# Latent attention, quantised gated feed-forward and routed experts over four batches

A Trainium2 kernel in raw Bass, and a series of changes to it. Each change is traced through the code, then its result is given.

The kernel runs four phases: a low-rank latent projection with normalisation, causal attention over head pairs, a gated feed-forward on rounded 8-bit-range values, and eight routed experts. Each phase gives each engine it uses its own instruction stream, and the main loops over batches, head pairs or experts are `Fori` loops whose index enters the semaphore counts. Most products are taken by `split_matmul`, which multiplies high and low parts of each fp32 operand and accumulates three products in a PSUM bank; the scalar engine mostly writes the high part and the vector engine mostly subtracts to get the low part. Within a phase, all order between engines comes from explicit semaphores, with each wait naming the total number of increments expected by that batch, pass or turn. `Chain` does the same for dependent instructions within one engine.

## The inputs

The reference program's inputs, by name, type and shape:

~~~text
x: float32 [4, 512, 512]
fside_BxS2xS2_0: float32 [4, 512, 512]
ctx_1024: float32 [4, 512, 256]
L0_attn_q_a_w: float32 [384, 512]
L0_attn_q_a_ln_w: float32 [384]
L0_attn_q_b_w: float32 [3072, 384]
L0_attn_kv_a_w: float32 [192, 512]
L0_attn_kv_a_ln_w: float32 [128]
L0_attn_kv_b_w: float32 [4096, 128]
L0_attn_o_w: float32 [512, 2048]
L0_ffn_Wg: float32 [8, 512, 512]
L0_ffn_Wu: float32 [8, 512, 512]
L0_ffn_Wd: float32 [8, 512, 512]
L0_ffn_Wr: float32 [512, 8]
L0_ffn_temperature: float32 [1]
~~~

## The kernel

This version passes the check below. Parts that the changes do not touch are left out, as marked.

~~~python
from contextlib import ExitStack
import numpy as np
import concourse.bass as bass
from concourse import mybir
F32 = mybir.dt.float32
F32R = mybir.dt.float32r
BF16 = mybir.dt.bfloat16
ALU = mybir.AluOpType
ACT = mybir.ActivationFunctionType
AX_X = mybir.AxisListType.X
P = 128
B, S, D = 4, 512, 512
H, NOPE, ROPE, VD = 16, 128, 64, 128
QL, KL = 384, 128
QB = S // P
NT = B * QB
KD = D // P
KQ = QL // P
NP = H // 2
E, FF = 8, 512
KF = FF // P
INNER = 256
RMS_EPS, LN_EPS, Q_EPS, QMAX = 1e-6, 1e-5, 1e-6, 127.0
SCALE = float(NOPE + ROPE) ** -0.5
MASKED = -1e30
ROUND = 1.5 * 2.0 ** 23
SWAP = [(i + 16) % 32 for i in range(32)]
SEEN = [(q + 1) * P for q in range(QB)]
def past(engine, semaphore, count):
    if not (isinstance(count, int) and count == 0):
        engine.wait_ge(semaphore, count)
class Chain:
    def __init__(self, engine, semaphore, base=0):
        self.engine, self.semaphore, self.base, self.n = engine, semaphore, base, 0
    def link(self, instruction):
        self.n += 1
        instruction.then_inc(self.semaphore, 1)
        self.engine.wait_ge(self.semaphore, self.base + self.n)
class Space:
    def __init__(self, nc, stack):
        self.nc, self.stack = nc, stack
    def sb(self, name, shape, dtype=F32):
        return self.stack.enter_context(self.nc.sbuf_tensor(name, shape, dtype))
    def psum(self, name, shape, dtype=F32):
        return self.stack.enter_context(self.nc.psum_tensor(name, shape, dtype))
    def sem(self, name):
        return self.stack.enter_context(self.nc.semaphore(name))
    def banks(self, name, n):
        return [self.psum(f"{name}{i}", [P, 512]) for i in range(n)]
def split_matmul(nc, out, w_hi, w_lo, x_hi, x_lo, start, stop):
    nc.tensor.matmul(out, w_hi, x_hi, start=start, stop=False)
    nc.tensor.matmul(out, w_hi, x_lo, start=False, stop=False)
    return nc.tensor.matmul(out, w_lo, x_hi, start=False, stop=stop)
def latent_phase(nc, g, io):
    with ExitStack() as stack:
# ... lines 56 to 103 left out
        def _(sp):
            sp.dma_start(wa[:], io["w_a"].rearrange("(k p) n -> p k n", p=P)).then_inc(weights_in, 16)
            sp.dma_start(wr[:], io["w_kr"].rearrange("(k p) n -> p k n", p=P)).then_inc(weights_in, 16)
            xt_view = io["x_t"].rearrange("b (k p) n -> b p k n", p=P)
            sp.dma_start(x_t[:], xt_view[0]).then_inc(x_in, 16)
            for dst, name in ((g.ident, "ident"), (mask_in, "mask"), (g.cos, "cos"), (g.sin, "sin"), (g.ones, "ones")):
                sp.dma_start(dst[:], io[name]).then_inc(consts_in, 16)
            sp.dma_start(kv_gain[:], io["kv_ln"].partition_broadcast(P)).then_inc(consts_in, 16)
            sp.dma_start(g.q_gain[:], io["q_ln"]).then_inc(consts_in, 16)
            sp.dma_start(g.res[:], io["x"].rearrange("b (t p) n -> p (b t) n", p=P)).then_inc(consts_in, 16)
            with sp.Fori(1, B) as b:
                sp.wait_ge(x_split, b)
                sp.dma_start(x_t[:], xt_view[bass.ts(b, 1)].rearrange("b p k n -> (b p) k n")).then_inc(x_in, 16)
            sp.wait_ge(consts_in, 8 * 16)
        @block.scalar
        def _(act):
            act.wait_ge(weights_in, 32)
            nc.scalar.activation(wa_hi[:], wa[:], ACT.Copy).then_inc(w_split, 1)
            nc.scalar.activation(wr_hi[:], wr[:], ACT.Copy).then_inc(w_split, 1)
            with act.Fori(0, B) as b:
                act.wait_ge(x_in, (b + 1) * 16)
                nc.scalar.activation(x_hi[:], x_t[:], ACT.Copy).then_inc(x_split_hi, 1)
                for t in range(QB):
                    act.wait_ge(lat_mm, QB * b + t + 1)
                    nc.scalar.activation(junk[:, t, 0:QL], product[t][:, 0:QL], ACT.Square,
                                         accum_out=ssq[:, t, 0:1])
                    nc.scalar.activation(junk[:, t, QL:], product[t][:, QL:QL + KL], ACT.Square,
                                         accum_out=ssq[:, t, 1:2]).then_inc(squared, 1)
                act.wait_ge(mean_ready, b + 1)
                nc.scalar.activation(rms[:], ms[:], ACT.Sqrt).then_inc(root_ready, 1)
                for c in range(KQ + 1):
                    act.wait_ge(turn_mm, (KQ + 1) * b + c + 1)
                    bank = turned[c % 3]
                    dst = g.qn_hi[:, c, bass.ts(b, S)] if c < KQ else g.key_hi[:, bass.ts(b, S)]
                    nc.scalar.activation(dst, bank[:], ACT.Copy).then_inc(turn_hi, 1)
                act.wait_ge(rot_ready, b + 1)
                nc.scalar.activation(g.kr_hi[:, bass.ts(b, S)], rot[:], ACT.Copy).then_inc(rot_hi_ready, 1)
        @block.vector
        def _(dve):
            start = Chain(dve, dve_step)
            dve.wait_ge(w_split, 2)
            nc.vector.tensor_tensor(wa_lo[:], wa[:], wa_hi[:].bitcast(F32), ALU.subtract).then_inc(w_split, 1)
            nc.vector.tensor_tensor(wr_lo[:], wr[:], wr_hi[:].bitcast(F32), ALU.subtract).then_inc(w_split, 1)
            dve.wait_ge(consts_in, 8 * 16)
            nc.vector.tensor_copy(g.ident_b[:], g.ident[:])
            nc.vector.tensor_copy(g.mask[:], mask_in[:])
            start.link(nc.vector.tensor_scalar(g.q_gain[:], g.q_gain[:], SCALE, None, ALU.mult))
            STEPS = 7
            with dve.Fori(0, B) as b:
                chain = Chain(dve, dve_step, b * STEPS + 1)
                dve.wait_ge(x_split_hi, b + 1)
                nc.vector.tensor_tensor(x_lo[:], x_t[:], x_hi[:].bitcast(F32), ALU.subtract).then_inc(x_split, 1)
                dve.wait_ge(squared, QB * (b + 1))
                nc.vector.tensor_scalar(ms[:, :, 0], ssq[:, :, 0], 1.0 / QL, RMS_EPS, ALU.mult, ALU.add)
                chain.link(nc.vector.tensor_scalar(ms[:, :, 1], ssq[:, :, 1], 1.0 / KL, RMS_EPS, ALU.mult, ALU.add))
                chain.link(nc.vector.tensor_copy(nt[:], ms[:]))
                dve.sem_inc(mean_ready, 1)
                dve.wait_ge(root_ready, b + 1)
                chain.link(nc.vector.reciprocal(rstd[:], rms[:]))
                chain.link(nc.vector.tensor_tensor(nt[:], nt[:], rstd[:], ALU.mult))
                chain.link(nc.vector.tensor_tensor(nt[:], nt[:], rstd[:], ALU.mult))
                chain.link(nc.vector.tensor_scalar(nt[:], nt[:], -0.5, 1.5, ALU.mult, ALU.add))
                chain.link(nc.vector.tensor_tensor(rstd[:], rstd[:], nt[:], ALU.mult))
                assert chain.n == STEPS
                for t in range(QB):
                    nc.vector.tensor_scalar(latent[:, t, 0:QL], product[t][:, 0:QL], rstd[:, t, 0:1],
                                            None, ALU.mult)
                    nc.vector.scalar_tensor_tensor(latent[:, t, QL:], product[t][:, QL:], rstd[:, t, 1:2],
                                                   kv_gain[:], ALU.mult, ALU.mult).then_inc(normed, 1)
                dve.wait_ge(normed, QB * (b + 1))
                value = latent[:, :, QL:]
                nc.vector.tensor_copy(g.val_hi[:, bass.ts(b, QB), :], value).then_inc(values_done, 1)
                dve.wait_ge(values_done, 2 * b + 1)
                nc.vector.tensor_tensor(g.val_lo[:, bass.ts(b, QB), :], value,
                                        g.val_hi[:, bass.ts(b, QB), :].bitcast(F32),
                                        ALU.subtract).then_inc(values_done, 1)
                dve.wait_ge(rot_mm, b + 1)
                nc.vector.tensor_tensor(rot[:], rotary[:], g.cos[:], ALU.mult)
                nc.vector.stream_shuffle(rot_swapped[:], rotary[:], SWAP).then_inc(rot_read, 1)
                for c in range(KQ + 1):
                    dve.wait_ge(turn_hi, (KQ + 1) * b + c + 1)
                    bank = turned[c % 3]
                    hi, lo = ((x[:, c, bass.ts(b, S)] for x in (g.qn_hi, g.qn_lo)) if c < KQ
                              else (x[:, bass.ts(b, S)] for x in (g.key_hi, g.key_lo)))
                    nc.vector.tensor_tensor(lo, bank[:], hi.bitcast(F32), ALU.subtract).then_inc(turn_lo, 1)
                dve.wait_ge(rot_hi_ready, b + 1)
                nc.vector.tensor_tensor(g.kr_lo[:, bass.ts(b, S)], rot[:], g.kr_hi[:, bass.ts(b, S)].bitcast(F32),
                                        ALU.subtract).then_inc(rot_split, 1)
                dve.wait_ge(rot_split, b + 1)
        @block.gpsimd
        def _(pool):
            pool.wait_ge(consts_in, 8 * 16)
            with pool.Fori(0, B) as b:
                pool.wait_ge(rot_read, b + 1)
                nc.gpsimd.tensor_tensor(rot_swapped[:], rot_swapped[:], g.sin[:], ALU.mult).then_inc(pool_step, 1)
                pool.wait_ge(pool_step, b + 1)
                nc.gpsimd.tensor_tensor(rot[:], rot[:], rot_swapped[:], ALU.add).then_inc(rot_ready, 1)
        @block.tensor
        def _(pe):
            pe.wait_ge(w_split, 4)
            pe.wait_ge(consts_in, 8 * 16)
            with pe.Fori(0, B) as b:
                pe.wait_ge(x_split, b + 1)
                for t in range(QB):
                    for k in range(KD):
                        last = split_matmul(nc, product[t][:], x_hi[:, k, t * P:(t + 1) * P],
                                            x_lo[:, k, t * P:(t + 1) * P], wa_hi[:, k, :], wa_lo[:, k, :],
                                            k == 0, k == KD - 1)
                    last.then_inc(lat_mm, 1)
                for k in range(KD):
                    last = split_matmul(nc, rotary[:], wr_hi[:, k, :], wr_lo[:, k, :], x_hi[:, k, :],
                                        x_lo[:, k, :], k == 0, k == KD - 1)
                last.then_inc(rot_mm, 1)
                pe.wait_ge(normed, QB * (b + 1))
                for c in range(KQ + 1):
                    if c == 3:
                        pe.wait_ge(turn_lo, (KQ + 1) * b + 1)
                    for t in range(QB):
                        last = nc.tensor.transpose(turned[c % 3][:, t * P:(t + 1) * P],
                                                   latent[:, t, c * P:(c + 1) * P], g.ident[:])
                    last.then_inc(turn_mm, 1)
def attention_phase(nc, g, io):
    NS = 2 * B
    with ExitStack() as stack:
# ... lines 228 to 257 left out
        GROUPS = ((3,), (2, 0), (1,))
        NG = len(GROUPS)
        def score_at(q):
            bank, at = {3: (0, 0), 2: (1, 0), 0: (1, 3 * P), 1: (2, 0)}[q]
            return score[bank][:, at:at + SEEN[q]]
        def probs_at(h, q, start, size):
            at = sum(SEEN[:q]) + start
            return probs[:, h, at:at + size]
        def pt_at(x, k):
            at = sum(S - i * P for i in range(k))
            return x[:, at:at + S - k * P]
        def turned_at(k):
            bank, at = {0: (turned[0], 0), 1: (turned[1], 0), 3: (turned[1], 3 * P), 2: (score[2], 2 * P)}[k]
            return bank[:, at:at + S - k * P]
# ... lines 272 to 301 left out
        FRONT = 16
# ... lines 303 to 311 left out
        def front_index(s, last):
            return 4 + sum(len(front_uses(i, False)) for i in range(s))
        PROLOGUE = [("wq", 0), ("rope", 0), ("query", 0), ("wq", 1)]
        @block.sync
        def _(sp):
            wq_n = io["wq_nope"].rearrange("h d c -> d h c")
            wk_n = io["w_kv"][:, 0:NOPE, :].rearrange("h d c -> d h c")
            wv_n = io["w_kv"][:, NOPE:, :].rearrange("h d c -> d h c")
            wo_n = io["w_o_t"].rearrange("(h p) n -> p h n", p=P)
            wr_n = io["wq_rope_t"].rearrange("(k p) n -> p k n", p=P)
            def load_queries(p):
                sp.dma_start(raw_q[:], wq_n[:, bass.ts(p, 2), :]).then_inc(fold_in, 16)
                sp.dma_start(raw_k[:], wk_n[:, bass.ts(p, 2), :]).then_inc(fold_in, 16)
                sp.dma_start(raw_r[:], wr_n[:, :, bass.ts(p, P)]).then_inc(rope_in, 16)
            def load_outputs(p):
                sp.dma_start(raw_v[:], wv_n[:, bass.ts(p, 2), :]).then_inc(outw_in, 16)
                sp.dma_start(raw_o[:], wo_n[:, bass.ts(p, 2), :]).then_inc(outw_in, 16)
            load_queries(0)
            load_outputs(0)
            with sp.Fori(1, NP) as p:
                sp.wait_ge(wq_ready, 2 * p)
                sp.wait_ge(wr_ready, p)
                load_queries(p)
                sp.wait_ge(wo_ready, 2 * p)
                load_outputs(p)
# ... lines 337 to 342 left out
        def _(pe):
# ... lines 344 to 382 left out
            def scores(p, s):
                b, h = s // 2, s % 2
                pe.wait_ge(q_ready, NS * p + s + 1)
                pe.wait_ge(rope_ready, B * p + b + 1)
                past(pe, exp_done, NG * (NS * p + s))
                for q in [q for group in GROUPS for q in group]:
# ... lines 389 to 396 left out
                    if q != 2:
                        last.then_inc(score_mm, 1)
            def turn(j, s, parts, scored=0):
                h = s % 2
                if 0 in parts:
# ... lines 402 to 405 left out
                for k in parts:
# ... lines 407 to 409 left out
                    if k != 1:
                        last.then_inc(turn_mm, 1)
            def mix(j, s, n_out):
                b = s // 2
                past(pe, mix_ready, j)
                if n_out is not None:
                    pe.wait_ge(out_added, n_out)
                for i, (k, ready) in enumerate(((0, 1), (1, 2), (3, 2), (2, 3))):
                    pe.wait_ge(turn_lo, 3 * j + ready)
                    t = b * QB + k
                    last = split_matmul(nc, mixed[:, k * P:S], g.val_hi[:, t, :], g.val_lo[:, t, :],
                                        pt_at(pt_hi, k), pt_at(pt_lo, k), i == 0, i == QB - 1)
                last.then_inc(mix_mm, 1)
            def project(n, tiles):
                for t in tiles:
                    if t == 0:
                        pe.wait_ge(mix_ready, 2 * n + 2)
                        past(pe, out_added, QB * n)
                    bank = outp if t % 2 == 0 else mixed
                    if t >= 2:
                        pe.wait_ge(out_added, QB * n + t - 1)
                    for h in range(2):
                        last = split_matmul(nc, bank[:], mix_hi[:, h, t * P:(t + 1) * P],
                                            mix_lo[:, h, t * P:(t + 1) * P], wo_hi[:, h, :], wo_lo[:, h, :],
                                            h == 0, h == 1)
                    last.then_inc(out_mm, 1)
            def pair(p, first, last):
                for s in range(NS):
                    j = NS * p + s
                    back = not (first and s == 0)
                    uses = [place(p, *u) for u in front_uses(s, last)]
                    if s == 0:
# ... lines 442 to 480 left out
        def _(act):
            def front_one(kind, p, a, index):
                if kind == "outw":
                    act.wait_ge(front_mm, index + 1)
                    nc.scalar.activation(wo_hi[:, a, :], front[:], ACT.Copy).then_inc(outw_hi, 1)
                elif kind == "query":
                    act.wait_ge(front_mm, index + 1)
                    nc.scalar.activation(q_hi[:], front[:], ACT.Copy).then_inc(q_hi_ready, 1)
                elif kind == "rope":
                    act.wait_ge(rope_turned, B * p + a + 1)
                    nc.scalar.activation(qr[0:64, 0, :], rot[0:64, :], ACT.Copy)
                    nc.scalar.activation(qr[64:P, 1, :], rot[64:P, :], ACT.Copy).then_inc(rope_hi, 1)
            def softmax(j, h, first_two):
                if not first_two:
                    act.wait_ge(turn_mm, 3 * (j - 1))
                for i, group in enumerate(GROUPS):
                    act.wait_ge(max_ready, NG * j + i + 1)
                    for q in group:
                        last = nc.scalar.activation(probs_at(h, q, 0, SEEN[q]), score_at(q), ACT.Exp,
                                                    bias=neg_max[:, h, q:q + 1], accum_out=row_sum[:, h, q:q + 1])
                    last.then_inc(exp_done, 1)
            def turn(j, parts):
                for i in parts:
                    act.wait_ge(turn_mm, 3 * j + i + 1)
                    for k in ((0,), (1, 3), (2,))[i]:
                        last = nc.scalar.activation(pt_at(pt_hi, k), turned_at(k), ACT.Copy)
                    last.then_inc(turn_hi, 1)
            def mix(j, h):
                act.wait_ge(mix_mm, j + 1)
                nc.scalar.activation(mix_hi[:, h, :], mixed[:], ACT.Copy).then_inc(mix_hi_ready, 1)
            def pair(p, first, last):
                for s in range(NS):
                    j = NS * p + s
                    back = not (first and s == 0)
                    uses = front_uses(s, last)
                    index = FRONT * p + front_index(s, last)
                    softmax(j, s % 2, first and s < 2)
                    if back:
                        turn(j - 1, (0, 1))
                        if s % 2:
                            turn(j - 1, (2,))
                    for i, (kind, a) in enumerate(uses):
                        if kind in ("rope", "query"):
                            front_one(kind, p, a, index + i)
                    if back:
                        if s % 2 == 0:
                            turn(j - 1, (2,))
                        mix(j - 1, (s - 1) % 2)
                    for i, (kind, a) in enumerate(uses):
                        if kind == "outw":
                            front_one(kind, p, a, index + i)
            for i, (kind, a) in enumerate(PROLOGUE):
                front_one(kind, 0, a, i)
            over_pairs(act, pair)
            turn(NS * NP - 1, (0, 1, 2))
            mix(NS * NP - 1, 1)
        @block.vector
        def _(dve):
# ... lines 539 to 547 left out
            def front_one(kind, p, a, index):
                if kind == "wq":
                    dve.wait_ge(front_mm, index + 1)
                    src = front[:, 0:KQ * KL].rearrange("p (c n) -> p c n", c=KQ)
                    split_columns(wq_hi[:, a], wq_lo[:, a], src, 3 * p + (1 if a == 0 else 3), wq_ready)
                    if a == 0:
                        dve.wait_ge(rope_in, 16 * (p + 1))
                        split_columns(wr_hi, wr_lo, raw_r, 3 * p + 2, wr_ready)
                elif kind == "outw":
                    dve.wait_ge(outw_hi, 2 * p + a + 1)
                    nc.vector.tensor_tensor(wo_lo[:, a, :], front[:], wo_hi[:, a, :].bitcast(F32),
                                            ALU.subtract).then_inc(wo_ready, 1)
                elif kind == "rope":
                    dve.wait_ge(front_mm, index + 1)
                    past(dve, rope_ready, B * p + a)
                    nc.vector.tensor_tensor(rot[:], front[:], g.cos[:], ALU.mult)
                    nc.vector.stream_shuffle(rot_swapped[:], front[:], SWAP).then_inc(rope_read, 1)
                else:
                    dve.wait_ge(q_hi_ready, NS * p + a + 1)
                    nc.vector.tensor_tensor(q_lo[:], front[:], q_hi[:].bitcast(F32),
                                            ALU.subtract).then_inc(q_ready, 1)
            def maxima(j, h):
                for i, group in enumerate(GROUPS):
                    dve.wait_ge(score_mm, NG * j + i + 1)
# ... lines 572 to 574 left out
            def normalise(j, h):
# ... lines 576 to 581 left out
                last.then_inc(probs_ready, 1)
            def turn(j, parts):
                for i in parts:
                    dve.wait_ge(turn_hi, 3 * j + i + 1)
# ... lines 586 to 589 left out
            def mix(j, h):
                dve.wait_ge(mix_hi_ready, j + 1)
                nc.vector.tensor_tensor(mix_lo[:, h, :], mixed[:], mix_hi[:, h, :].bitcast(F32),
                                        ALU.subtract).then_inc(mix_ready, 1)
            def add(n, b, tiles):
                for t in tiles:
                    bank = outp if t % 2 == 0 else mixed
                    row = g.res[:, b * QB + t, :]
                    dve.wait_ge(out_mm, QB * n + t + 1)
                    nc.vector.tensor_tensor(row, bank[:], row, ALU.add).then_inc(out_added, 1)
            def pair(p, first, last):
                for s in range(NS):
# ... lines 602 to 642 left out
        @block.gpsimd
        def _(pool):
            def rope(n):
                pool.wait_ge(rope_read, n + 1)
                nc.gpsimd.tensor_tensor(rot_swapped[:], rot_swapped[:], g.sin[:], ALU.mult).then_inc(rope_swapped, 1)
                pool.wait_ge(rope_swapped, n + 1)
                nc.gpsimd.tensor_tensor(rot[:], rot[:], rot_swapped[:], ALU.add).then_inc(rope_turned, 1)
                pool.wait_ge(rope_hi, n + 1)
                nc.gpsimd.tensor_tensor(qr[64:P, 0, :], rot[0:64, :], qr[0:64, 0, :].bitcast(F32), ALU.subtract)
                nc.gpsimd.tensor_tensor(qr[0:64, 1, :], rot[64:P, :], qr[64:P, 1, :].bitcast(F32),
                                        ALU.subtract).then_inc(rope_ready, 1)
            with pool.Fori(0, B * NP) as n:
                rope(n)
# ... lines 656 to 676 left out
NORM_STEPS = 8
def quant_phase(nc, g, io):
    with ExitStack() as stack:
# ... lines 680 to 723 left out
        step_mm = m.sem("step_mm")
        step_read = m.sem("step_read")
        qout_mm = m.sem("qout_mm")
        qout_read = m.sem("qout_read")
        silu_done = m.sem("silu_done")
        batch_done = m.sem("batch_done")
        variance_ready = m.sem("variance_ready")
        nroot_ready = m.sem("nroot_ready")
        dve_step = m.sem("quant_dve_step")
        block = stack.enter_context(nc.Block())
        LINEARS = ((0, w1, KD), (1, w2, INNER // P))
        TURNS = 2 * sum(n for _, _, n in LINEARS)
        @block.sync
        def _(sp):
            def load(b):
                for w, name in ((w1, "w_gate_up"), (w2, "w_down")):
                    view = io[name].rearrange("b (t p) n -> b p t n", p=P)[bass.ts(b, 1)]
                    sp.dma_start(w[:], view.rearrange("b p t n -> (b p) t n")).then_inc(w_in, 16)
            load(0)
            with sp.Fori(1, B) as b:
                sp.wait_ge(batch_done, b)
                load(b)
        @block.scalar
        def _(act):
            act.wait_ge(variance_ready, 1)
            nc.scalar.activation(inv[:], newton[:], ACT.Sqrt).then_inc(nroot_ready, 1)
            with act.Fori(0, B) as b:
                for i, w, n in LINEARS:
                    act.wait_ge(ratio_ready, 2 * b + i + 1)
                    nc.scalar.activation(root[:, 0:n], ratio[:, 0:n], ACT.Sqrt).then_inc(qroot_ready, 1)
                    for side, data in ((0, xs), (1, ws)):
                        act.wait_ge(scaled, 4 * b + 2 * i + side + 1)
                        for t in range(QB):
                            row = data[:, t, 0:n * P]
                            last = nc.scalar.activation(row, row, ACT.Identity, bias=round_bias[:],
                                                        scale=per[:, side, t:t + 1])
                        last.then_inc(rounded, 1)
                    act.wait_ge(step_mm, 2 * b + i + 1)
                    nc.scalar.activation(wstep[:], step_bank[:], ACT.Copy).then_inc(step_read, 1)
                    for c in range(n):
                        act.wait_ge(qturn_mm, TURNS * b + (0, 2 * KD)[i] + c + 1)
                        nc.scalar.activation(xq_t[:, c, :], turned[0][:, 0:S], ACT.Copy).then_inc(qturn_read, 1)
                    if i == 0:
                        for t in range(QB):
                            act.wait_ge(qout_read, 2 * QB * b + t + 1)
                            nc.scalar.activation(gated[:, t, :], hidden[:, t, 0:INNER], ACT.Silu).then_inc(silu_done, 1)
                act.wait_ge(variance_ready, b + 2)
                nc.scalar.activation(inv[:, 0:QB], newton[:, 0:QB], ACT.Sqrt).then_inc(nroot_ready, 1)
        @block.vector
        def _(dve):
# ... lines 774 to 778 left out
            BATCH = 46
            with dve.Fori(0, B) as b:
                chain = Chain(dve, dve_step, start.n + b * BATCH)
                res = g.res[:, bass.ts(b, QB), :]
                for i, w, n in LINEARS:
                    x = res if i == 0 else gated[:]
                    width = n * P
                    dve.wait_ge(w_in, 32 * (b + 1))
                    for side, data in ((0, x), (1, w[:])):
                        nc.vector.tensor_reduce(amax[:, side, 0:width], data.rearrange("p t k -> p k t"), AX_X,
# ... lines 789 to 810 left out
                    for side, data, dst in ((0, x, xs), (1, w[:], ws)):
# ... lines 812 to 819 left out
                        chain.link(nc.vector.tensor_scalar(step[:, side, :], rowmax[:, side, :], 1.0 / QMAX, None,
                                                           ALU.mult))
                        nc.vector.reciprocal(per[:, side, :], step[:, side, :]).then_inc(scaled, 1)
                    dve.wait_ge(spread_mm, 2 * (2 * b + i) + 2)
                    for t in range(KD):
                        last = nc.vector.tensor_scalar(diag[:, 0, t, :], g.ident[:], step[:, 1, t:t + 1], None, ALU.mult)
                    last.then_inc(diag_ready, 1)
                    for side, data, dst in ((0, xs, xq), (1, ws, wq)):
                        dve.wait_ge(rounded, 4 * b + 2 * i + side + 1)
                        v = data[:, :, 0:width]
                        chain.link(nc.vector.tensor_scalar(v, v, ROUND - QMAX, ROUND + QMAX, ALU.max, ALU.min))
                        nc.vector.tensor_scalar(dst[:, :, 0:width], v, -ROUND, None, ALU.add).then_inc(quantised, 1)
                    for c in range(n):
                        dve.wait_ge(qturn_mm, TURNS * b + (0, 2 * KD)[i] + n + c + 1)
                        nc.vector.tensor_copy(wq_t[:, c, :], turned[1][:, 0:D]).then_inc(qturn_read, 1)
                    dve.wait_ge(step_read, 2 * b + i + 1)
                    for t in range(QB):
                        dve.wait_ge(qout_mm, 2 * QB * b + QB * i + t + 1)
                        nc.vector.scalar_tensor_tensor(hidden[:, t, :], out[:], step[:, 0, t:t + 1], wstep[:],
                                                       ALU.mult, ALU.mult).then_inc(qout_read, 1)
                    dve.wait_ge(qout_read, 2 * QB * b + QB * (i + 1))
                    if i == 0:
                        dve.wait_ge(silu_done, QB * (b + 1))
                        chain.link(nc.vector.tensor_tensor(gated[:], gated[:], hidden[:, :, INNER:], ALU.mult))
                    else:
                        chain.link(nc.vector.tensor_tensor(res, res, hidden[:], ALU.add))
                last = norm_rows(nc, dve, chain, g.carry, lambda t: g.res[:, bass.ds(b * QB + t, 1), :], QB, stats, mean_var,
                                 inv, newton, variance_ready, nroot_ready, b + 2)
                last.then_inc(batch_done, 1)
                assert chain.n == BATCH, chain.n
        @block.tensor
        def _(pe):
            with pe.Fori(0, B) as b:
                for i, w, n in LINEARS:
                    width = n * P
                    for side in range(2):
                        pe.wait_ge(amax_ready, 2 * (2 * b + i) + side + 1)
                        for k in range(n):
                            last = nc.tensor.transpose(top_bank[side][:, k * P:(k + 1) * P],
                                                       amax[:, side, k * P:(k + 1) * P], g.ident[:])
                        last.then_inc(top_mm, 1)
                    for side in range(2):
                        pe.wait_ge(diag_ready, 3 * (2 * b + i) + side + 1)
                        nc.tensor.matmul(spread[side][:, 0:width], g.ones[:], diag[:, side, 0:n, :],
                                         start=True, stop=True).then_inc(spread_mm, 1)
                    pe.wait_ge(diag_ready, 3 * (2 * b + i) + 3)
                    nc.tensor.matmul(step_bank[:], g.ones[:], diag[:, 0, :, :], start=True, stop=True).then_inc(step_mm, 1)
                    for side, data in ((0, xq), (1, wq)):
                        pe.wait_ge(quantised, 2 * (2 * b + i) + side + 1)
                        for c in range(n):
                            if (i, side, c) != (0, 0, 0):
                                pe.wait_ge(qturn_read, TURNS * b + (0, 2 * KD)[i] + side * n + c)
                            for t in range(QB):
                                last = nc.tensor.transpose(turned[side][:, t * P:(t + 1) * P],
                                                           data[:, t, c * P:(c + 1) * P], g.ident_b[:])
                            last.then_inc(qturn_mm, 1)
                    pe.wait_ge(qturn_read, TURNS * b + (0, 2 * KD)[i] + 2 * n)
                    for t in range(QB):
                        if (i, t) != (0, 0):
                            pe.wait_ge(qout_read, 2 * QB * b + QB * i + t)
                        for c in range(n):
                            last = nc.tensor.matmul(out[:], xq_t[:, c, t * P:(t + 1) * P], wq_t[:, c, :],
                                                    start=c == 0, stop=c == n - 1)
                        last.then_inc(qout_mm, 1)
def expert_phase(nc, g, io):
    lower, upper, centre = 0.5 - float(np.log(4.0 / 3.0)), 0.5, 1.0 / float(np.e)
    with ExitStack() as stack:
        m = Space(nc, stack)
        x_hi = m.sb("xt_hi", [P, KD, NT * P], F32R)
# ... lines 889 to 934 left out
        SPLITS = 2 * KF + 1
# ... lines 936 to 941 left out
        def _(sp):
            views = [io[k].rearrange("e (k p) n -> e p k n", p=P) for k in ("w_g", "w_u", "w_d")]
            sp.dma_start(wr[:], io["w_router"].rearrange("(k p) e -> p k e", p=P)).then_inc(router_in, 16)
            sp.dma_start(temp[:], io["temperature"].partition_broadcast(P)).then_inc(router_in, 16)
            for i in range(3):
                sp.dma_start(raw[i][:], views[i][0]).then_inc(w_in[i], 16)
            with sp.Fori(1, E) as e:
                sp.wait_ge(w_ready, SPLITS * e - 1)
                for i in range(2):
                    sp.dma_start(raw[i][:], views[i][bass.ts(e, 1)].rearrange("e p k n -> (e p) k n")).then_inc(w_in[i], 16)
                sp.wait_ge(w_ready, SPLITS * e)
                sp.dma_start(raw[2][:], views[2][bass.ts(e, 1)].rearrange("e p k n -> (e p) k n")).then_inc(w_in[2], 16)
            out = io["out"].rearrange("b (t p) n -> p (b t) n", p=P)
            for b in range(B):
                sp.wait_ge(normed, b + 1)
                sp.dma_start(out[:, b * QB:(b + 1) * QB, :], g.res[:, b * QB:(b + 1) * QB, :]).then_inc(out_done, 16)
            sp.wait_ge(out_done, 16 * B)
        @block.tensor
        def _(pe):
            for t in range(NT):
                bank = down[t % QB]
                if t >= QB:
                    pe.wait_ge(xturn_lo, t - QB + 1)
                for k in range(KD):
                    last = nc.tensor.transpose(bank[:, k * P:(k + 1) * P], g.res[:, t, k * P:(k + 1) * P], g.ident[:])
                last.then_inc(xturn_mm, 1)
            pe.wait_ge(router_in, 32)
            pe.wait_ge(h_ready, 2)
            for t in range(NT):
                pe.wait_ge(xturn_lo, t + 1)
                for k in range(KD):
                    tile = slice(t * P, (t + 1) * P)
                    last = split_matmul(nc, gate[0][:, t * E:(t + 1) * E], x_hi[:, k, tile], x_lo[:, k, tile],
                                        wr_hi[:, k, :], wr_lo[:, k, :], k == 0, k == KD - 1)
            last.then_inc(logit_mm, 1)
            pe.wait_ge(logit_scaled, 1)
            with pe.Fori(0, E) as e:
                for b in range(B):
                    turn = B * e + b
                    tokens = slice(b * S, (b + 1) * S)
                    for f in range(KF):
                        n = KF * turn + f
                        if b == 0:
                            pe.wait_ge(w_ready, SPLITS * e + 2 * f + 2)
                        pe.wait_ge(h_ready, n - 1 + 2)
                        for which, bank in ((0, gate[f % 2]), (1, up[f % 2])):
                            for k in range(KD):
                                cols = slice(f * P, (f + 1) * P)
                                last = split_matmul(nc, bank[:], w_hi[which][:, k, cols], w_lo[which][:, k, cols],
                                                    x_hi[:, k, tokens], x_lo[:, k, tokens], k == 0, k == KD - 1)
                        last.then_inc(gate_up_mm, 1)
                    if b == 0:
                        pe.wait_ge(w_ready, SPLITS * (e + 1))
                    for part in (range(KF - 1), range(KF - 1, KF)):
                        pe.wait_ge(h_split, KF * turn + part[-1] + 1)
                        for t in range(QB):
                            for f in part:
                                last = split_matmul(nc, down[t][:], h_hi[:, f, t * P:(t + 1) * P],
                                                    h_lo[:, f, t * P:(t + 1) * P], w_hi[2][:, f, :], w_lo[2][:, f, :],
                                                    f == 0, f == KF - 1)
                            if part[-1] == KF - 1:
                                last.then_inc(down_mm, 1)
        @block.scalar
        def _(act):
            for t in range(NT):
                act.wait_ge(xturn_mm, t + 1)
                nc.scalar.activation(x_hi[:, :, t * P:(t + 1) * P],
                                     down[t % QB][:].rearrange("p (k n) -> p k n", k=KD), ACT.Copy).then_inc(xturn_hi, 1)
            def split(e, after):
                for i, (which, cols) in enumerate(split_slices()):
                    if i < 2:
                        act.wait_ge(w_in[which], 16 * (e + 1))
                    elif which == 2:
                        act.wait_ge(w_in[2], 16 * (e + 1))
                    if after is not None:
                        if which == 2:
                            act.wait_ge(down_mm, B * QB * e)
                        elif which == 0:
                            act.wait_ge(gate_up_mm, B * KF * e - KF + i // 2 + 1)
                    nc.scalar.activation(w_hi[which][:, :, cols], raw[which][:, :, cols],
                                         ACT.Copy).then_inc(w_hi_ready, 1)
            def silus(e, b):
                for f in range(KF):
                    n = KF * (B * e + b) + f
                    act.wait_ge(gate_up_mm, n + 1)
                    act.wait_ge(h_ready, n + 2)
                    nc.scalar.activation(silu[:], gate[f % 2][:], ACT.Silu).then_inc(silu_ready, 1)
                    act.wait_ge(h_ready, n + 3)
                    nc.scalar.activation(h_hi[:, f, :], h[:], ACT.Copy).then_inc(h_hi_ready, 1)
            split(0, None)
            act.wait_ge(logit_scaled, 1)
            nc.scalar.activation(r[1][:], r[0][:], ACT.Exp, scale=-1.0).then_inc(exp_ready, 1)
            act.wait_ge(near_ready, 1)
            nc.scalar.activation(r[1][:], r[0][:], ACT.Exp, scale=-1.0 / 0.1)
            nc.scalar.activation(r[2][:], r[0][:], ACT.Exp, scale=-1.0 / 0.3).then_inc(exp_ready, 1)
            with act.Fori(0, E - 1) as e:
                for b in range(B):
                    silus(e, b)
                split(e + 1, True)
            for b in range(B):
                silus(E - 1, b)
            for b in range(B):
                act.wait_ge(variance_ready, b + 1)
                nc.scalar.activation(inv[:, 0:QB], newton[:, 0:QB], ACT.Sqrt).then_inc(root_ready, 1)
        @block.vector
        def _(dve):
# ... lines 1048 to 1107 left out
            def batches(e):
                for b in range(B):
                    turn = B * e + b
                    for f in range(KF):
                        n = KF * turn + f
                        dve.wait_ge(silu_ready, n + 1)
                        nc.vector.tensor_tensor(h[:], up[f % 2][:], silu[:], ALU.mult).then_inc(h_ready, 1)
                        dve.wait_ge(h_hi_ready, n + 1)
                        nc.vector.tensor_tensor(h_lo[:, f, :], h[:], h_hi[:, f, :].bitcast(F32),
                                                ALU.subtract).then_inc(h_split, 1)
                        dve.wait_ge(h_split, n + 1)
                    for t in range(QB):
                        tile = b * QB + t
                        dve.wait_ge(down_mm, QB * turn + t + 1)
                        row = g.res[:, tile, :]
                        nc.vector.scalar_tensor_tensor(row, down[t][:], weight[:, tile, bass.ds(e, 1)], row,
                                                       ALU.mult, ALU.add).then_inc(down_added, 1)
            with dve.Fori(0, E - 1) as e:
                batches(e)
                split(e + 1)
            batches(E - 1)
            dve.wait_ge(down_added, QB * B * E)
            for b in range(B):
                last = norm_rows(nc, dve, chain, g.carry, lambda t: g.res[:, b * QB + t, :], QB, stats, mean_var, inv, newton,
                                 variance_ready, root_ready, b + 1)
                chain.link(last)
                dve.sem_inc(normed, 1)
def build(nc, io):
    with ExitStack() as stack:
        m = Space(nc, stack)
# ... lines 1138 to 1161 left out
def rotary_order():
    half = ROPE // 2
    return np.concatenate([np.r_[q * 16:q * 16 + 16, half + q * 16:half + q * 16 + 16] for q in range(2)])
# ... lines 1165 to 1206 left out
def kernel(**inputs):
# ... lines 1208 to 1211 left out
    io = {k: nc.dram_tensor(f"in_{k}", v.shape, mybir.dt.from_np(v.dtype), kind="ExternalInput").ap()
          for k, v in arrays.items()}
    io["out"] = nc.dram_tensor("out_y", (B, S, D), F32, kind="ExternalOutput").ap()
# ... lines 1215 to 1218 left out
~~~

## The check

Each version is built for the chip and then run in the instruction-level simulator with its race detector on. The run must end, and the outputs must be finite and agree with the reference within bounds. A version can fail by a data race (a PSUM bank conflict among them), a semaphore race, a deadlock, NaN or inf, wrong values, a read of memory that it has not written, or a refusal by the build. The simulator fills memory that was never written with NaN and refuses most reads of bytes that still belong to an earlier tile.

## Change 1, to the kernel above

~~~diff
--- before.py
+++ after.py
@@ -867,16 +867,14 @@
                     for side, data in ((0, xq), (1, wq)):
                         pe.wait_ge(quantised, 2 * (2 * b + i) + side + 1)
                         for c in range(n):
-                            if (i, side, c) != (0, 0, 0):
-                                pe.wait_ge(qturn_read, TURNS * b + (0, 2 * KD)[i] + side * n + c)
+                            pe.wait_ge(qturn_read, TURNS * b + (0, 2 * KD)[i] + side * n + c)
                             for t in range(QB):
                                 last = nc.tensor.transpose(turned[side][:, t * P:(t + 1) * P],
                                                            data[:, t, c * P:(c + 1) * P], g.ident_b[:])
                             last.then_inc(qturn_mm, 1)
                     pe.wait_ge(qturn_read, TURNS * b + (0, 2 * KD)[i] + 2 * n)
                     for t in range(QB):
-                        if (i, t) != (0, 0):
-                            pe.wait_ge(qout_read, 2 * QB * b + QB * i + t)
+                        pe.wait_ge(qout_read, 2 * QB * b + QB * i + t)
                         for c in range(n):
                             last = nc.tensor.matmul(out[:], xq_t[:, c, t * P:(t + 1) * P], wq_t[:, c, :],
                                                     start=c == 0, stop=c == n - 1)
@@ -994,6 +992,7 @@
                         pe.wait_ge(w_ready, SPLITS * (e + 1))
                     for part in (range(KF - 1), range(KF - 1, KF)):
                         pe.wait_ge(h_split, KF * turn + part[-1] + 1)
+                        pe.wait_ge(down_added, QB * turn)
                         for t in range(QB):
                             for f in part:
                                 last = split_matmul(nc, down[t][:], h_hi[:, f, t * P:(t + 1) * P],
~~~

The change makes the tensor engine's `qturn_read` and `qout_read` waits in `quant_phase` unconditional and adds a `down_added` wait before the down matmuls in `expert_phase`. Two things are to be checked: whether `qturn_read` and `qout_read` reach the counts named at each batch's first transpose and first `out` matmul without that work having run, and whether `down_added` reaches `QB * turn` without the matmuls held behind it.

`TURNS` is 2 * (4 + 2) = 12. In each pass the scalar engine adds `n` to `qturn_read` with its copies into `xq_t`, and the vector engine adds `n` with its copies into `wq_t`, so b finished batches give 12b. The newly waited case asks for `TURNS * b` = 12b. In the previous batch the tensor engine already waited for that total, through `TURNS * b + (0, 2 * KD)[i] + 2 * n` at `i` = 1. `qout_read` gains `QB` = 4 per pass, 8 per batch, and the new case asks for 8b, the reads of earlier batches. Batch 0 asks for 0 of each, which any value meets.

`down_added` gains one per tile, four per turn, each add waiting for `down_mm` at `QB * turn + t + 1`. Turn k asks for 4k, the adds of turns 0 to k - 1. Their matmuls stand ahead of this wait on the tensor engine. The adds fed by turn k's own matmuls only supply counts 4k + 1 to 4k + 4. Each new wait is therefore met by work that precedes it.

Verdict: it passes the check.

Result: the version passed the check.

## Change 2, to the kernel above

~~~diff
--- before.py
+++ after.py
@@ -144,9 +144,7 @@
             dve.wait_ge(w_split, 2)
             nc.vector.tensor_tensor(wa_lo[:], wa[:], wa_hi[:].bitcast(F32), ALU.subtract).then_inc(w_split, 1)
             nc.vector.tensor_tensor(wr_lo[:], wr[:], wr_hi[:].bitcast(F32), ALU.subtract).then_inc(w_split, 1)
-            dve.wait_ge(consts_in, 8 * 16)
-            nc.vector.tensor_copy(g.ident_b[:], g.ident[:])
-            nc.vector.tensor_copy(g.mask[:], mask_in[:])
+            dve.wait_ge(consts_in, 9 * 16)
             start.link(nc.vector.tensor_scalar(g.q_gain[:], g.q_gain[:], SCALE, None, ALU.mult))
             STEPS = 7
             with dve.Fori(0, B) as b:
@@ -165,6 +163,7 @@
                 chain.link(nc.vector.tensor_scalar(nt[:], nt[:], -0.5, 1.5, ALU.mult, ALU.add))
                 chain.link(nc.vector.tensor_tensor(rstd[:], rstd[:], nt[:], ALU.mult))
                 assert chain.n == STEPS
+                dve.wait_ge(turn_mm, (KQ + 1) * b)
                 for t in range(QB):
                     nc.vector.tensor_scalar(latent[:, t, 0:QL], product[t][:, 0:QL], rstd[:, t, 0:1],
                                             None, ALU.mult)
@@ -178,6 +177,7 @@
                                         g.val_hi[:, bass.ts(b, QB), :].bitcast(F32),
                                         ALU.subtract).then_inc(values_done, 1)
                 dve.wait_ge(rot_mm, b + 1)
+                dve.wait_ge(rot_split, b)
                 nc.vector.tensor_tensor(rot[:], rotary[:], g.cos[:], ALU.mult)
                 nc.vector.stream_shuffle(rot_swapped[:], rotary[:], SWAP).then_inc(rot_read, 1)
                 for c in range(KQ + 1):
~~~

The change drops the vector copies into `g.ident_b` and `g.mask`, raises that engine's `consts_in` wait to `9 * 16`, and adds waits on `turn_mm` and `rot_split`. Two things are to be checked: whether the transfers that increment `consts_in` bring it to `9 * 16`, and whether `g.ident_b` and `g.mask` are written before their first readers in the later phases.

In `latent_phase` the sync engine issues five transfers in the loop over `ident`, `mask`, `cos`, `sin` and `ones`, then `kv_gain`, `g.q_gain` and `g.res`, each with `.then_inc(consts_in, 16)`. Its other transfers raise `weights_in` or `x_in`. Eight times 16 is 128, and `dve.wait_ge(consts_in, 9 * 16)` asks for 144, so the vector engine stops before its batch loop.

The two deleted copies wrote `g.ident_b` and `g.mask`; the transposes of `quant_phase` read `g.ident_b[:]`. Losing these writes is a second fault, but those readers belong to later phases, which are not reached.

The circle closes in batch 0. Without the vector engine `x_split` stays at 0, so the tensor engine parks at `pe.wait_ge(x_split, b + 1)` and the sync engine at `sp.wait_ge(x_split, b)` for b = 1. `lat_mm` stays at 0, which holds the scalar engine after its first `x_hi` copy. `rot_read` stays at 0, which holds gpsimd. Nothing left to run adds to `consts_in`, and the phase deadlocks.

Verdict: it deadlocks.

Result: the version deadlocked.

~~~text
DeadlockException: Deadlock detected!
simulate(): machine quiescent with 47 timeline(s) still parked — deadlock:
  core 0 I-101: parked on DeviceAcquire { device: Engine { engine: Activation, component: WAIT_STAGE }, role: OTHER, parts: DeviceParts { mask: 65535, mode: 0 } }
  core 0 I-157: parked on SemWait { wait: SyncWait { sync_type: semaphore, id: 101, ant_name: Some("consts_in"), wait_mode: sem_ge_imm, wait_value: Some(144), wait_reg: None }, receive_overhead_ns: 7 }
  core 0 I-160: parked on DeviceAcquire { device: Engine { engine: DVE, component: WAIT_STAGE }, role: OTHER, parts: DeviceParts { mask: 65535, mode: 0 } }
  core 0 I-299: parked on SemWait { wait: SyncWait { sync_type: semaphore, id: 116, ant_name: Some("rot_read"), wait_mode: sem_ge_reg, wait_value: None, wait_reg: Some("Pool_tmp_296") }, receive_overhead_ns: 35 }
[cut]
~~~

## Change 3, to the kernel above

~~~diff
--- before.py
+++ after.py
@@ -424,7 +424,7 @@
                 for t in tiles:
                     if t == 0:
                         pe.wait_ge(mix_ready, 2 * n + 2)
-                        past(pe, out_added, QB * n)
+                        pe.wait_ge(out_added, QB * n)
                     bank = outp if t % 2 == 0 else mixed
                     if t >= 2:
                         pe.wait_ge(out_added, QB * n + t - 1)
@@ -559,7 +559,7 @@
                                             ALU.subtract).then_inc(wo_ready, 1)
                 elif kind == "rope":
                     dve.wait_ge(front_mm, index + 1)
-                    past(dve, rope_ready, B * p + a)
+                    dve.wait_ge(rope_ready, B * p + a)
                     nc.vector.tensor_tensor(rot[:], front[:], g.cos[:], ALU.mult)
                     nc.vector.stream_shuffle(rot_swapped[:], front[:], SWAP).then_inc(rope_read, 1)
                 else:
@@ -735,14 +735,12 @@
         TURNS = 2 * sum(n for _, _, n in LINEARS)
         @block.sync
         def _(sp):
-            def load(b):
-                for w, name in ((w1, "w_gate_up"), (w2, "w_down")):
-                    view = io[name].rearrange("b (t p) n -> b p t n", p=P)[bass.ts(b, 1)]
-                    sp.dma_start(w[:], view.rearrange("b p t n -> (b p) t n")).then_inc(w_in, 16)
-            load(0)
-            with sp.Fori(1, B) as b:
+            with sp.Fori(0, B) as b:
                 sp.wait_ge(batch_done, b)
-                load(b)
+                sp.dma_start(w1[:], io["w_gate_up"].rearrange("b (t p) n -> b p t n", p=P)[bass.ts(b, 1)]
+                             .rearrange("b p t n -> (b p) t n")).then_inc(w_in, 16)
+                sp.dma_start(w2[:], io["w_down"].rearrange("b (t p) n -> b p t n", p=P)[bass.ts(b, 1)]
+                             .rearrange("b p t n -> (b p) t n")).then_inc(w_in, 16)
         @block.scalar
         def _(act):
             act.wait_ge(variance_ready, 1)
~~~

The change replaces two `past` calls in `attention_phase` with plain `wait_ge` calls and folds the first weight load of `quant_phase` into a loop starting at batch 0. Two things are to be checked: whether `wait_ge` on `out_added` and `rope_ready` builds and passes at count zero, and whether each load into `w1` and `w2` follows the previous batch's last read, with batch 0 free to start.

`past` emits `engine.wait_ge(semaphore, count)` except when `count` is the Python integer 0. Every other call of the two changed lines is therefore the same instruction. The new cases are `project` at `n` = 0, asking for `out_added` at 0, and the rope step at `p` = 0, `a` = 0, asking for `rope_ready` at 0. An integer count is an ordinary argument, as in `dve.wait_ge(w_split, 2)`, and a greater-or-equal test against 0 is true of a semaphore that only counts up. Both build and pass at once.

`batch_done` gains 1 per batch, on the last instruction of the vector engine's batch. `w1` and `w2` reach the computation through that engine's `data` operands, ahead of that increment; the scalar engine works on `ws` and the tensor engine on `wq`. The load of batch b waits for b increments, so for b = 1 to 3 it keeps the old order. Batch 0 waits for 0 and starts at once. Two transfers of 16 still match `dve.wait_ge(w_in, 32 * (b + 1))`.

Verdict: it passes the check.

Result: the version passed the check.

## Change 4, to the kernel above

~~~diff
--- before.py
+++ after.py
@@ -1115,7 +1115,6 @@
                         dve.wait_ge(h_hi_ready, n + 1)
                         nc.vector.tensor_tensor(h_lo[:, f, :], h[:], h_hi[:, f, :].bitcast(F32),
                                                 ALU.subtract).then_inc(h_split, 1)
-                        dve.wait_ge(h_split, n + 1)
                     for t in range(QB):
                         tile = b * QB + t
                         dve.wait_ge(down_mm, QB * turn + t + 1)
~~~

The change removes the vector engine's wait on `h_split` after each subtraction that writes `h_lo` in `batches`. Two things are to be checked: whether the next write of `h` is ordered after the subtraction that reads `h`, and whether the tensor engine's own `h_split` waits cover every `h_lo` slice that its down matmuls read.

In step n the vector engine writes `h` with `nc.vector.tensor_tensor(h[:], up[f % 2][:], silu[:], ALU.mult)` and then reads it in the subtraction into `h_lo`. Within a turn, the next write of `h` is the product of step n + 1, which now waits only for `silu_ready` at n + 2. The scalar engine issues that Silu after `act.wait_ge(h_ready, n + 2)`, which for step n + 1 means `h_ready` at n + 3. That is the value it also awaits before copying `h` of step n, so product n supplies it. The subtraction of step n comes after that product and raises only `h_split`. At `f` = 0, 1 or 2 no wait carries its completion to the next write; after `f` = 3 the `down_mm` waits do.

Queue position does not replace the wait: the Trainium skill's VectorE page says a following op that is not held starts before the pipe empties.

On the tensor engine, `KF * turn + part[-1] + 1` is 4 * turn + 3 for slices 0 to 2 and 4 * turn + 4 for slice 3. Every `h_lo` slice is covered. The unordered pair is the read of `h` at `f` = 0, 1 or 2 and the write at the next `f`: a data race.

Verdict: it fails with a data race.

Result: the version failed with a data race.

~~~text
RaceCondition: Single-core race (core 0)
WRITE(h) without proper synchronization with prior op READ(h) which is DVE instruction #2036, but this WRITE is only synchronized with DVE instructions through #2035.
Prior Instruction I-6772 : DVE TensorTensor wait:S[h_hi_ready]>=R[DVE_tmp_6767] out=[dt.float32r@h_lo_set:[[2048, 128], [1, 512]]] in=[dt.float32@h_set:[[512, 128], [1, 512]], dt.float32@h_hi_set:[[2048, 128], [1, 512]]] op=AluOpType.subtract  update:S[h_split]++1
Current Instruction I-6776 : DVE TensorTensor wait:S[silu_ready]>=R[DVE_tmp_6773] out=[dt.float32@h_set:[[512, 128], [1, 512]]] in=[dt.float32@up_bank1_set:[[512, 128], [1, 512]], dt.float32@silu_set:[[512, 128], [1, 512]]] op=AluOpType.mult  update:S[h_ready]++1
~~~

## Change 5, to the kernel above

~~~diff
--- before.py
+++ after.py
@@ -189,10 +189,9 @@
                 dve.wait_ge(rot_hi_ready, b + 1)
                 nc.vector.tensor_tensor(g.kr_lo[:, bass.ts(b, S)], rot[:], g.kr_hi[:, bass.ts(b, S)].bitcast(F32),
                                         ALU.subtract).then_inc(rot_split, 1)
-                dve.wait_ge(rot_split, b + 1)
         @block.gpsimd
         def _(pool):
-            pool.wait_ge(consts_in, 8 * 16)
+            pool.wait_ge(consts_in, 9 * 16)
             with pool.Fori(0, B) as b:
                 pool.wait_ge(rot_read, b + 1)
                 nc.gpsimd.tensor_tensor(rot_swapped[:], rot_swapped[:], g.sin[:], ALU.mult).then_inc(pool_step, 1)
@@ -201,15 +200,17 @@
         @block.tensor
         def _(pe):
             pe.wait_ge(w_split, 4)
-            pe.wait_ge(consts_in, 8 * 16)
+            pe.wait_ge(consts_in, 9 * 16)
             with pe.Fori(0, B) as b:
                 pe.wait_ge(x_split, b + 1)
+                pe.wait_ge(normed, QB * b)
                 for t in range(QB):
                     for k in range(KD):
                         last = split_matmul(nc, product[t][:], x_hi[:, k, t * P:(t + 1) * P],
                                             x_lo[:, k, t * P:(t + 1) * P], wa_hi[:, k, :], wa_lo[:, k, :],
                                             k == 0, k == KD - 1)
                     last.then_inc(lat_mm, 1)
+                pe.wait_ge(rot_read, b)
                 for k in range(KD):
                     last = split_matmul(nc, rotary[:], wr_hi[:, k, :], wr_lo[:, k, :], x_hi[:, k, :],
                                         x_lo[:, k, :], k == 0, k == KD - 1)
~~~

The change removes the vector engine's closing `rot_split` wait, raises the `consts_in` waits of the gpsimd and tensor engines to `9 * 16`, and adds tensor-engine waits on `normed` and `rot_read`. Two things are to be checked: whether the next batch's write of `rot` is ordered after the subtraction into `g.kr_lo` that reads it, and whether `consts_in` reaches `9 * 16`.

In batch b the subtraction into `g.kr_lo` reads `rot`. The next write is `nc.vector.tensor_tensor(rot[:], rotary[:], g.cos[:], ALU.mult)` in batch b + 1, on the same engine. Between them stand the seven `chain.link` calls of batch b + 1, each waiting on `dve_step` for a vector instruction queued behind the subtraction. The Trainium skill's PSUM page calls the VectorE queue strict FIFO, so those waits put the subtraction before the write. This place holds.

`consts_in` gets five transfers from the loop over constants and one each for `kv_gain`, `g.q_gain` and `g.res`: 8 * 16 = 128. Both raised waits ask for 144, and no further transfer adds to it.

The tensor engine therefore stops before its batch loop, as does gpsimd. `lat_mm` stays at 0, so the scalar engine parks at its first `lat_mm` wait. `squared` then stays at 0, and the vector engine, past its own `8 * 16` wait, parks at `squared` for 4 with `x_split` at 1. The sync engine loads batch 1 and parks at `x_split` for 2. All five engines are held: a deadlock.

Verdict: it deadlocks.

Result: the version deadlocked.

~~~text
DeadlockException: Deadlock detected!
simulate(): machine quiescent with 11 timeline(s) still parked — deadlock:
  The program has branches, so an instruction said to be still to come may never run.
  Core 0: PL is stuck at I-291 (RegisterMove, just before kernel.py:197): consts_in (Sem101) is 128 and must be >= 144. Everything found on this core that adds to it has run; SP I-62 (DMACopy, kernel.py:113) is the last in program order.
  Core 0: PE is stuck at I-308 (RegisterMove): consts_in (Sem101) is 128 and must be >= 144. Everything found on this core that adds to it has run; SP I-62 (DMACopy, kernel.py:113) is the last in program order.
[cut]
~~~

## Change 6, to the kernel above

~~~diff
--- before.py
+++ after.py
@@ -835,6 +835,8 @@
                     dve.wait_ge(step_read, 2 * b + i + 1)
                     for t in range(QB):
                         dve.wait_ge(qout_mm, 2 * QB * b + QB * i + t + 1)
+                        if i == 0 and t == 0:
+                            dve.wait_ge(silu_done, QB * b)
                         nc.vector.scalar_tensor_tensor(hidden[:, t, :], out[:], step[:, 0, t:t + 1], wstep[:],
                                                        ALU.mult, ALU.mult).then_inc(qout_read, 1)
                     dve.wait_ge(qout_read, 2 * QB * b + QB * (i + 1))
@@ -860,9 +862,12 @@
                         last.then_inc(top_mm, 1)
                     for side in range(2):
                         pe.wait_ge(diag_ready, 3 * (2 * b + i) + side + 1)
+                        if side == 0:
+                            pe.wait_ge(scaled, 2 * (2 * b + i))
                         nc.tensor.matmul(spread[side][:, 0:width], g.ones[:], diag[:, side, 0:n, :],
                                          start=True, stop=True).then_inc(spread_mm, 1)
                     pe.wait_ge(diag_ready, 3 * (2 * b + i) + 3)
+                    pe.wait_ge(step_read, 2 * b + i)
                     nc.tensor.matmul(step_bank[:], g.ones[:], diag[:, 0, :, :], start=True, stop=True).then_inc(step_mm, 1)
                     for side, data in ((0, xq), (1, wq)):
                         pe.wait_ge(quantised, 2 * (2 * b + i) + side + 1)
~~~

The change adds three waits in `quant_phase`: the vector engine on `silu_done` before a batch's first write of `hidden`, and the tensor engine on `scaled` and `step_read` before the `spread` and `step_bank` matmuls. Two things are to be checked: whether `scaled` and `step_read` reach their counts from earlier passes alone, and whether `silu_done` reaches `QB * b` before batch `b` needs it.

Each pass (b, i) has two sides, and each side ends in one `nc.vector.reciprocal(...)` that adds 1 to `scaled`. Passes before (b, i) number 2b + i, so they give `2 * (2 * b + i)`, exactly the count asked before `spread[0]` is written. The increments of the current pass are numbered above it. The earlier reciprocals stand ahead of this pass's work on the vector engine, and their `spread` matmuls ahead of this wait on the tensor engine. `step_read` gains 1 per pass from the scalar copy of `step_bank`, and 2b + i asks for earlier passes only; each was fed by an earlier `step_mm`. Pass (0, 0) asks for 0 of both. Neither wait depends on matmuls held behind it.

`silu_done` gains `QB` = 4 per batch, all at `i` = 0. The new wait of batch b asks for 4b. In batch b - 1 the vector engine has already passed `dve.wait_ge(silu_done, QB * (b + 1))`, which there asked for 4b, so the count is present on arrival. Batch 0 asks for 0. All three waits only repeat an order that earlier work has established.

Verdict: it passes the check.

Result: the version passed the check.

## Change 7, on top of change 1

~~~diff
--- before.py
+++ after.py
@@ -992,8 +992,9 @@
                         pe.wait_ge(w_ready, SPLITS * (e + 1))
                     for part in (range(KF - 1), range(KF - 1, KF)):
                         pe.wait_ge(h_split, KF * turn + part[-1] + 1)
-                        pe.wait_ge(down_added, QB * turn)
                         for t in range(QB):
+                            if part[0] == 0:
+                                pe.wait_ge(down_added, QB * turn - QB + t + 1 + QB)
                             for f in part:
                                 last = split_matmul(nc, down[t][:], h_hi[:, f, t * P:(t + 1) * P],
                                                     h_lo[:, f, t * P:(t + 1) * P], w_hi[2][:, f, :], w_lo[2][:, f, :],
~~~

The change replaces the one `down_added` wait per part with a wait per tile, in the first part only, for `QB * turn - QB + t + 1 + QB`. Two things are to be checked: whether `down_added` can reach that count before the turn's matmuls into `down[t]` have run, and whether the second part's matmuls into `down[t]` are ordered after the previous turn's read of that bank.

`QB * turn - QB + t + 1 + QB` equals 4 * turn + t + 1. `down_added` gains one per tile from `nc.vector.scalar_tensor_tensor(row, down[t][:], ...)`, so turns before this one supply 4 * turn. The remaining t + 1 must come from adds of the same turn. The add of tile 0 waits for `down_mm` at 4 * turn + 1, and `last.then_inc(down_mm, 1)` runs only in the part with `part[-1] == KF - 1`, the second. The first part's matmuls, and the second part behind them, stand behind the wait that needs it.

The second part has no `down_added` wait of its own, but it follows the first part on the tensor engine, whose waits already demand more than the 4 * turn reads of earlier turns. That order would hold.

The circle closes in turn 0. The tensor engine has issued all four gate and up groups and waits at `t` = 0 for `down_added` at 1. The vector engine finishes its four `f` steps and waits for `down_mm` at 1. The scalar engine waits for `gate_up_mm` at 5. Both `down_added` and `down_mm` stay at 0: a deadlock.

Verdict: it deadlocks.

Result: the version deadlocked.

~~~text
DeadlockException: Deadlock detected!
simulate(): machine quiescent with 40 timeline(s) still parked — deadlock:
  core 0 I-5755: parked on DeviceAcquire { device: Engine { engine: PE, component: WAIT_STAGE }, role: OTHER, parts: DeviceParts { mask: 65535, mode: 0 } }
  core 0 I-5755: parked on SemWait { wait: SyncWait { sync_type: semaphore, id: 191, ant_name: Some("down_added"), wait_mode: sem_ge_reg, wait_value: None, wait_reg: Some("PE_tmp_5631") }, receive_overhead_ns: 29 }
  core 0 I-5756: parked on DeviceAcquire { device: Engine { engine: PE, component: WAIT_STAGE }, role: OTHER, parts: DeviceParts { mask: 65535, mode: 0 } }
  core 0 I-5757: parked on DeviceAcquire { device: Engine { engine: PE, component: WAIT_STAGE }, role: OTHER, parts: DeviceParts { mask: 65535, mode: 0 } }
[cut]
~~~
